# A change to a kernel

A Trainium2 kernel in raw Bass. Each change is traced through the code before it is run; then its result is given, and at the end why.

## The inputs

From the reference program:

~~~python
kernel_name = 'mk_seq_preln_d1_jaxref_r8_9bf31f'
~~~

The reference program's inputs, by name, type and shape:

~~~text
L0_attn_hidden_states: float32 [8, 512, 128]
L0_attn_Wq: float32 [128, 512]
L0_attn_Wk: float32 [128, 512]
L0_attn_Wv: float32 [128, 512]
L0_attn_Wbeta: float32 [128, 64]
L0_attn_Wtg: float32 [128, 64]
L0_attn_mode_logits: float32 [8, 8]
L0_attn_log_decay: float32 [8, 8]
L0_attn_omega_log_scale: float32 [8, 8]
L0_attn_Wg: float32 [128, 512]
L0_attn_Wo: float32 [512, 128]
L0_ffn_gate_w: float32 [8, 128]
L0_ffn_w13_weight: float32 [8, 512, 128]
L0_ffn_w2_weight: float32 [8, 128, 256]
~~~

## The kernel

This version passes the check below. Parts that the changes do not touch are left out, as marked.

~~~python
from contextlib import ExitStack
import concourse.bass as bass
from concourse import mybir
F32 = mybir.dt.float32
ALU = mybir.AluOpType
ACT = mybir.ActivationFunctionType
AX_X = mybir.AxisListType.X
B, T, D = 8, 512, 128
H, DK, DV, M = 8, 64, 64, 8
HALF = DK // 2
C = 32
NC = T // C
SPAN = 64
SUPER = T // SPAN
NSEQ = H * B
NT = T // 128
PAIRS = M // 2
# ... lines 18 to 20 left out
HM = H * M
E_X, GROUPS, INTER = 8, 4, 256
# ... lines 23 to 48 left out
def program(nc, x, Wq, Wk, Wv, Wbeta, Wtg, mode_logits, log_decay, omega_log, Wg, Wo, gate_w, w13, w2,
            c_mat, c_pos, c_col, c_small, out):
    def dram(name, shape):
        return nc.dram_tensor(name, shape, F32, kind="Internal").ap()
    KQ_s = dram("KQ_s", (H, B, 128, NT, 2 * WIN))
    V_s = dram("V_s", (H, B, SPAN, SUPER, DV))
    G_s = dram("G_s", (H, B, 2, M, T))
    EG_s = dram("EG_s", (H, B, M, T))
    COL_s = dram("COL_s", (H, B, 128, 3, PAIRS, SUPER))
# ... lines 58 to 60 left out
    with ExitStack() as whole:
# ... lines 62 to 68 left out
        ident = keep("ident", [128, 128])
        prepare(nc, sems, fresh, x, Wq, Wk, Wv, Wbeta, Wtg, mode_logits, log_decay, omega_log,
                c_mat, c_pos, c_col, ident, XN_s, KQ_s, V_s, G_s, EG_s, COL_s, TAB_s)
        recurrence(nc, sems, fresh, c_mat, ident, KQ_s, V_s, G_s, EG_s, COL_s, TAB_s, O_s)
        experts(nc, sems, fresh, x, Wg, Wo, gate_w, w13, w2, c_small, ident, XN_s, O_s, out)
def prepare(nc, sems, fresh, x, Wq, Wk, Wv, Wbeta, Wtg, mode_logits, log_decay, omega_log,
            c_mat, c_pos, c_col, ident, XN_s, KQ_s, V_s, G_s, EG_s, COL_s, TAB_s):
    with ExitStack() as ctx:
# ... lines 77 to 87 left out
        with nc.Block() as block:
            @block.sync
            def _(sp):
                sp.dma_start(ident[:, :], c_mat[0]).then_inc(loaded, 16)
# ... lines 92 to 127 left out
        project(nc, sems, fresh, x, wq, wk, wv, wbt, rho, tri, ones_c, ident, XN_s, raw, KQ_s, V_s, G_s, EG_s)
        with ExitStack() as part:
            cols = part.enter_context(nc.sbuf_tensor("cols", [128, NSEQ, 3, PAIRS, SUPER], F32))
            with nc.Block() as block:
# ... lines 132 to 144 left out
                def _(act):
                    move(act.copy, exp_out, 1)
# ... lines 147 to 158 left out
def project(nc, sems, fresh, x, wq, wk, wv, wbt, rho, tri, ones_c, ident, XN_s, raw, KQ_s, V_s, G_s, EG_s):
    with ExitStack() as ctx:
# ... lines 161 to 177 left out
        ex = sb("ex", [128, NT, HM])
        gt, gt2, egt = sb("gt", [HM, T]), sb("gt2", [HM, T]), sb("egt", [HM, T])
        bank = [ps(f"bank{i}", [128, 512]) for i in range(8)]
        (loaded, dve_s, act_s, pool_s, std_in, std_out, xn_done, xt_done, xt_copied, proj, freed_q, freed_k,
         freed_v, freed_z, logs_in, logs_out, g_done, sums, exp_in, exp_out, gt_done, scaled, put, k_done) = sems[:24]
        DVE_BEFORE, DVE_TILE = 7, 2
        with nc.Fori(0, B) as b:
            with nc.Block() as block:
# ... lines 186 to 209 left out
                def _(pe):
                    pe.wait_ge(xn_done, 1)
                    for i in range(NT):
                        last = pe.transpose(bank[0][:, 128 * i:128 * i + 128], xs[:, i, :], ident[:, :])
                    last.then_inc(xt_done, 1)
# ... lines 215 to 239 left out
                def _(act):
# ... lines 241 to 243 left out
                    act.wait_ge(xt_done, 1)
                    act.copy(xT[:, :], bank[0][:, :]).then_inc(xt_copied, 1)
                    for i in range(NT):
# ... lines 247 to 250 left out
                        act.copy(qk[:, 0, i, :], bank[o][:, :]).then_inc(freed_q, 1)
                        act.activation(sqq[:, 0, :], bank[o][:, :], ACT.Square).then_inc(freed_q, 1)
                        act.copy(qk[:, 1, i, :], bank[o + 1][:, :])\
                           .then_inc(act_s, 1)
                        act.activation(sqq[:, 1, :], bank[o + 1][:, :], ACT.Square).then_inc(freed_k, 1)
                        act.copy(vv[:, i, :, :], bank[o + 2][:, :].rearrange("p (h d) -> p h d", h=H)).then_inc(freed_v, 1)
# ... lines 257 to 264 left out
                    act.copy(gt[:, :], bank[2][0:HM, :]).then_inc(gt_done, 1)
                    act.wait_ge(gt_done, 1)
                    act.activation(egt[:, :], gt[:, :], ACT.Exp).then_inc(gt_done, 1)
                    act.copy(gt2[:, :].rearrange("m (c d i) -> m c d i", d=2, i=C),
                             bcast(gt[:, :].rearrange("m (c d i) -> m c d i", d=2, i=C)[:, :, 1, :], 2, 2)).then_inc(gt_done, 1)
                    act.wait_ge(exp_in, 1)
                    act.activation(ex[:, :, :], raw[:, 1, bass.ds(b * NT, NT), :], ACT.Exp).then_inc(exp_out, 1)
# ... lines 272 to 275 left out
                def _(dve):
# ... lines 277 to 331 left out
                    v.link(dve.tensor_scalar(raw[:, 1, here, :], ex[:, :, :], -1.0, None, ALU.mult))
# ... lines 333 to 403 left out
def recurrence(nc, sems, fresh, c_mat, ident, KQ_s, V_s, G_s, EG_s, COL_s, TAB_s, O_s):
    GROUP = SUPER // 2
    with ExitStack() as ctx:
# ... lines 407 to 411 left out
        Qd = sb("Qd", [128, 2, PAIRS, T])
        KD = sb("KD", [128, 2, PAIRS, SUPER, DK])
        SC = sb("SC", [128, 3, PAIRS, SUPER, SPAN])
        DB = sb("DB", [128, PAIRS, SUPER, SPAN])
        XO, TM = sb("XO", [128, PAIRS, SUPER, C]), sb("TM", [128, PAIRS, SUPER, C])
        XN, ZM = sb("XN", [128, PAIRS, SUPER, SPAN]), sb("ZM", [128, PAIRS, SUPER, SPAN])
        V = sb("V", [128, 2, SUPER, DV])
        col = sb("col", [128, 2, 3, PAIRS, SUPER])
        decay = sb("decay", [128, 2, PAIRS, SUPER])
# ... lines 421 to 425 left out
        AL, XL, EL = sb("AL", [128, C, C]), sb("XL", [128, C, C]), sb("EL", [128, C * C // 4])
        below = sb("below", [128, SPAN])
        S = sb("S", [128, 2, PAIRS, DV])
        Sdec = sb("Sdec", [128, PAIRS, DV])
        R, W = sb("R", [128, PAIRS, DV]), sb("W", [128, PAIRS, DV])
# ... lines 431 to 436 left out
        (l_win, l_gr, l_eg, l_col, l_v, l_tab, pe_t, act_t, rot_k, rot_q, pe_s, d_ready, d_exp, scored,
         dve_s, qd_done, xt_done, pe_kd, kd_done, pe_m, act_m, pe_r, act_r, pe_w, act_w, pe_f, act_f,
         s_dec, pe_o, act_o, stored, l_const) = sems[:32]
        with nc.Block() as block:
            @block.sync
            def _(sp):
                sp.dma_start(below[:, :], c_mat[3, :, 0:SPAN]).then_inc(l_const, 16)
                sp.wait_ge(l_const, 16)
            @block.vector
            def _(dve):
# ... lines 447 to 449 left out
                for e in range(2):
                    rows = slice(64 * e + C, 64 * e + SPAN)
                    dve.tensor_copy(ZM[rows, :, :, C:], bcast(bcast(ident[rows, rows], 1, SUPER), 1, PAIRS)).then_inc(dve_s, 1)
                dve.wait_ge(dve_s, 8)
        fresh()
        RUNS, WRITES = SUPER, SUPER - 1
        def emit(n0, h0, odd, steps, first=False):
            sets = 1 if first else 0
            def here(eng, sem, dmas, k):
                if k or first:
                    eng.wait_ge(sem, 16 * dmas * (k + 1 if first else k))
            def parts(k):
                return (odd + k) % 2, (odd + k + 1) % 2
            def keys_and_queries(par):
                return slice(0, 3, 2) if par == 0 else slice(1, 3)
            def both_scores(par):
                return slice(0, 2) if par == 0 else slice(0, 3, 2)
            with nc.Block() as block:
                @block.sync
                def _(sp):
                    def load_win(n):
                        sp.dma_start(win[:, :, :], KQ_s.rearrange("h b p i e -> (h b) p i e")[bass.ds(n, 1)].rearrange("a p i e -> p (a i) e")).then_inc(l_win, 16)
                    def load_eg(n, slot):
                        for e in range(2):
                            sp.dma_start(EG[64 * e:64 * e + 64, slot],
                                         EG_s.rearrange("h b m t -> (h b) m t")[bass.ds(n, 1), e::2, :].broadcast_to([64, PAIRS, T])).then_inc(l_eg, 16)
                    def load_g(n):
                        for e in range(2):
                            for u in range(2):
                                at = 64 * e + C * u
                                sp.dma_start(DB[at:at + C].rearrange("p a c i -> p a (c i)"),
                                             G_s.rearrange("h b u m t -> (h b) u m t")[bass.ds(n, 1), u, e::2, :].broadcast_to([C, PAIRS, T])).then_inc(l_gr, 16)
                    def load_tab(h, ks):
                        for k in ks:
                            sp.dma_start(tab[:, k], TAB_s[bass.ds(h, 1), k].rearrange("a p b t -> (a p) b t")).then_inc(l_tab, 16)
                    if first:
                        load_win(n0 + 1)
                        load_tab(h0, range(4))
                        load_g(n0 + 1)
                        load_eg(n0 + 1, (odd + 1) % 2)
                    ran = prepared = loads = 0
                    for k, (runs, prepares, more) in enumerate(steps):
                        now, par = parts(k)
                        if prepares:
                            if k:
                                sp.wait_ge(pe_o, RUNS * k)
                            n = n0 + (k + 1)
                            sp.dma_start(col[:, par], COL_s.rearrange("h b p k a c -> (h b) p k a c")[bass.ds(n, 1)].rearrange("a p k b c -> (a p) k b c")).then_inc(l_col, 16)
                            for e in range(2):
                                sp.dma_start(V[64 * e:64 * e + 64, par],
                                             V_s.rearrange("h b t c e -> (h b) t c e")[bass.ds(n, 1)].rearrange("a t c e -> (a t) c e")).then_inc(l_v, 16)
                            prepared += 1
                        if more:
# ... lines 503 to 516 stand in the diff
                            loads += 1
                        if runs:
                            sp.wait_ge(act_o, k + 1)
                            sp.dma_start(O_s[bass.ds(n0 + k, 1)].rearrange("a (i p) v -> p (a i) v", p=128), O[:, k % 2]).then_inc(stored, 16)
                            ran += 1
                    if ran:
                        sp.wait_ge(stored, 16 * ran)
                    for sem, dmas in ((l_win, 1), (l_gr, 4), (l_eg, 2)):
                        if loads + sets:
                            sp.wait_ge(sem, 16 * dmas * (loads + sets))
                    if prepared:
                        sp.wait_ge(l_v, 32 * prepared)
                        sp.wait_ge(l_col, 16 * prepared)
                    if first or any(more and k == 6 for k, (_, _, more) in enumerate(steps)):
                        sp.wait_ge(l_tab, 64)
                @block.scalar
                def _(act):
                    token_rows = PR[0][:, :].rearrange("p (z a f) -> p z a f", z=2, a=PAIRS)
                    for k, (runs, prepares, more) in enumerate(steps):
# ... lines 536 to 546 stand in the diff
                        def first_block(e):
                            rows = slice(64 * e, 64 * e + C)
                            act.copy(XN[rows, :, :, 0:C], XO[rows, :, :, :]).then_inc(act_m, 1)
                        def transposed(sets, r):
                            act.wait_ge(pe_t, 4 * sets + r + 1)
                            if r == 0 and (k or runs or sets):
                                act.wait_ge(rot_k, NT * (k + 1))
                                act.wait_ge(rot_q, NT * (k + 1))
                            act.copy(kqT[:, r, :], PR[1][:, :]).then_inc(act_t, 1)
                        def exponential(c):
                            if c == 0:
                                act.wait_ge(d_ready, k + 1)
                                act.wait_ge(l_col, 16 * (k + 1))
                            for p in range(PAIRS):
                                last = act.activation(DB[:, p, c, :], DB[:, p, c, :], ACT.Exp, bias=col[:, par, 0, p, c:c + 1])
                            last.then_inc(d_exp, 1)
                        def token_keys(c):
                            if c % 2 == 0:
                                act.wait_ge(pe_kd, GROUP * k + c // 2 + 1)
                            for p in range(PAIRS):
                                last = act.activation(KD[:, par, p, c, :], token_rows[:, c % 2, p, :], ACT.Copy,
                                                      scale=col[:, par, 2, p, c:c + 1])
                            last.then_inc(kd_done, 1)
                        if first and k == 0:
                            for r in range(4):
# ... lines 572 to 592 stand in the diff
                        else:
                            plan = ACT_PLACES if prepares else [1] + [0] * (2 * SUPER - 1)
                            for c in range(SUPER):
                                if c:
                                    act.wait_ge(pe_r, WRITES * k + c)
                                    if c == 1 and k:
                                        act.wait_ge(l_col, 16 * k)
                                        act.wait_ge(qd_done, 5 * k)
                                    for p in range(PAIRS):
                                        last = act.activation(R[:, p, :], KS[:, 0, p, :], ACT.Copy, scale=col[:, now, 1, p, c:c + 1])
                                    last.then_inc(act_r, 1)
                                    if c < WRITES:
                                        for p in range(PAIRS):
                                            last = act.activation(Sdec[:, p, :], S[:, c % 2, p, :], ACT.Copy, scale=decay[:, now, p, c:c + 1])
                                        last.then_inc(s_dec, 1)
# ... lines 608 to 620 stand in the diff
                            act.copy(O[:, k % 2], OB[:, :, :]).then_inc(act_o, 1)
                            for job in jobs:
                                job()
                @block.vector
                def _(dve):
                    v = Chain(dve, dve_s)
                    for k, (runs, prepares, _) in enumerate(steps):
                        now, par = parts(k)
                        if not prepares:
                            continue
                        def only_below():
                            here(dve, l_gr, 4, k)
                            every = DB[:, :, :, :].rearrange("p a c i -> p (a c) i")
                            dve.tensor_tensor(every, every, bcast(below[:, :], 1, PAIRS * SUPER), ALU.add).then_inc(d_ready, 1)
                        def products(query, i):
                            t = slice(128 * i, 128 * i + 128)
                            plane = 2 if query else par
                            if i == 0:
                                if first or k == 7:
                                    dve.wait_ge(l_tab, 64)
                                if k + sets:
                                    dve.wait_ge(act_t, 4 * (k + sets))
                                if k:
                                    dve.wait_ge(pe_o, RUNS * k)
                                    dve.wait_ge(qd_done, 5 * k)
                                    dve.wait_ge(scored, SUPER * k)
                            at = 2 if query else 0
                            v(dve.tensor_tensor(tmpv[:, query], tab[:, at, :, t], bcast(kqT[:, at, t], 1, PAIRS), ALU.mult))
                            v(dve.tensor_tensor(KP[:, plane, :, t], tab[:, at + 1, :, t], bcast(kqT[:, at + 1, t], 1, PAIRS), ALU.mult))
                            marks[query] = v.n
                        def total(query, i):
                            t = slice(128 * i, 128 * i + 128)
                            plane = 2 if query else par
                            v.wait(marks[query])
                            dve.tensor_tensor(KP[:, plane, :, t], KP[:, plane, :, t], tmpv[:, query], ALU.add).then_inc(rot_q if query else rot_k, 1)
                        def rotate(i):
                            if i:
                                dve.wait_ge(rot_k, NT * k + i)
                            products(0, i)
                            if i:
                                dve.wait_ge(rot_q, NT * k + i)
                            products(1, i)
                            total(0, i)
                            total(1, i)
                        marks = [0, 0]
                        def decayed_q():
                            here(dve, l_eg, 2, k)
                            dve.tensor_copy(decay[:, par], EG[:, par, :, SPAN - 1::SPAN]).then_inc(qd_done, 1)
                            dve.wait_ge(rot_q, NT * (k + 1))
                            for i in range(NT):
                                t = slice(128 * i, 128 * i + 128)
                                dve.tensor_tensor(Qd[:, par, :, t], EG[:, par, :, t], KP[:, 2, :, t], ALU.mult).then_inc(qd_done, 1)
                        def take_scores(c):
                            dve.wait_ge(pe_s, SUPER * k + c + 1)
                            dve.wait_ge(d_exp, SUPER * k + c + 1)
                            dve.tensor_tensor(SC[:, both_scores(par), :, c, :],
                                              SP[c % 3][:, :].rearrange("p (a z i) -> p z a i", a=PAIRS, z=2),
                                              bcast(DB[:, :, c, :], 1, 2), ALU.mult).then_inc(scored, 1)
                        def to_lanes():
                            dve.wait_ge(scored, SUPER * (k + 1))
                            v(dve.transpose(AL[:, :, :], SC[:, 0, :, :, 0:C].rearrange("p a c i -> p i (a c)")))
                            v.link(dve.memset(XL[:, :, :], 0.0))
                            v.link(dve.memset(XL[:, :, :].rearrange("p i j -> p (i j)")[:, ::C + 1], 1.0))
                        def eliminate(r):
                            rows, done = C - 1 - r, r + 1
                            e = EL[:, 0:rows * done].rearrange("p (i j) -> p i j", i=rows)
                            v.link(dve.tensor_tensor(e, bcast(AL[:, r + 1:, r], 2, done), bcast(XL[:, r, 0:done], 1, rows), ALU.mult))
# ... lines 688 to 696 stand in the diff
                        rotate(2)
                        take_scores(0)
                        take_scores(1)
                        rotate(3)
                        take_scores(2)
                        take_scores(3)
                        decayed_q()
                        for c in range(4, SUPER):
                            take_scores(c)
                        to_lanes()
                        for r in range(C - 1):
                            eliminate(r)
                        from_lanes()
                @block.tensor
                def _(pe):
                    wins = turned = 0
                    token_rows = PR[0][:, :].rearrange("p (z a f) -> p z a f", z=2, a=PAIRS)
                    for k, (runs, prepares, more) in enumerate(steps):
                        now, par = parts(k)
                        def transposes(sets, r):
                            if r == 0:
# ... lines 718 to 724 stand in the diff
                                pe.wait_ge(act_t, 4 * sets + r)
                            off = WIN * (r // 2) + HALF * (r % 2)
                            for i in range(NT):
                                for e in range(2):
                                    last = pe.matmul(PR[1][64 * e:64 * e + 64, 128 * i:128 * i + 128], win[:, i, off:off + DK],
                                                     ident[:, :], start=True, stop=True)
# ... lines 731 to 745 stand in the diff
                                    for e in range(2):
# ... lines 747 to 754 stand in the diff
                            last.then_inc(pe_m, 1)
                        def scores(c):
                            i = c // 2
                            pe.wait_ge(rot_k, NT * k + i + 1)
                            pe.wait_ge(rot_q, NT * k + i + 1)
                            if c >= 3:
                                pe.wait_ge(scored, SUPER * k + c - 2)
                            elif k:
                                pe.wait_ge(scored, SUPER * k)
                            kq, t0, t1 = keys_and_queries(par), SPAN * c, SPAN * c + C
                            out = SP[c % 3][:, :].rearrange("p (a g i) -> p a g i", a=PAIRS, i=C)
                            for p in range(PAIRS):
                                for e in range(2):
                                    f = slice(64 * e, 64 * e + 64)
                                    pe.matmul(out[64 * e:64 * e + C, p].rearrange("p (z u) i -> p z (u i)", z=2), KP[f, par, p, t0:t1],
                                              KP[f, kq, p, t0:t0 + SPAN], start=True, stop=True)
                                for e in range(2):
                                    f = slice(64 * e, 64 * e + 64)
                                    last = pe.matmul(out[64 * e + C:64 * e + SPAN, p, 0::3, :], KP[f, par, p, t1:t1 + C],
                                                     KP[f, kq, p, t1:t1 + C], start=True, stop=True)
                            last.then_inc(pe_s, 1)
                        def token_keys(c2):
                            pe.wait_ge(rot_k, NT * k + c2 + 1)
# ... lines 778 to 784 stand in the diff
                                    for e in range(2):
                                        f = slice(64 * e, 64 * e + 64)
                                        last = pe.matmul(token_rows[f, z, p, :], KP[f, par, p, t0:t0 + SPAN], ident[f, f], start=True, stop=True)
                            last.then_inc(pe_kd, 1)
                        def read_state(c):
                            pe.wait_ge(act_f, WRITES * k + c)
                            for p in range(PAIRS):
                                for e in range(2):
                                    f = slice(64 * e, 64 * e + 64)
                                    last = pe.matmul(KS[f, 0, p, :], KP[f, now, p, SPAN * c:SPAN * c + SPAN], S[f, c % 2, p, :], start=True, stop=True)
                            last.then_inc(pe_r, 1)
                        def solve_values(c):
# ... lines 797 to 803 stand in the diff
                                    last = pe.matmul(WP[f, 0, p, :], XN[f, p, c, :], V[f, now, c, :], start=(p == 0), stop=(c == 0 and p == PAIRS - 1))
                            if c == 0:
                                last.then_inc(pe_w, 1)
                        def solve_reads(c):
                            pe.wait_ge(act_r, WRITES * k + c)
                            for p in range(PAIRS):
                                for e in range(2):
                                    f = slice(64 * e, 64 * e + 64)
                                    last = pe.matmul(WP[f, 0, p, :], XN[f, p, c, :], R[f, p, :], start=False, stop=(p == PAIRS - 1))
                            last.then_inc(pe_w, 1)
                        def keep_state(c):
                            pe.wait_ge(s_dec, (WRITES - 1) * k + c)
                            pe.matmul(KS[:, 1].rearrange("p a v -> p (a v)"), ident[:, :], Sdec[:, :, :].rearrange("p a v -> p (a v)"),
                                      start=True, stop=False)
                        def write_state(c):
                            if c == 0 and k:
                                pe.wait_ge(kd_done, SUPER * k)
                            for p in range(PAIRS):
                                for e in range(2):
                                    f = slice(64 * e, 64 * e + 64)
                                    last = pe.matmul(KS[f, 1, p, :], KD[f, now, p, c, :], W[f, p, :], start=(c == 0 and p == 0), stop=(p == PAIRS - 1))
# ... lines 825 to 861 stand in the diff
                        else:
# ... lines 863 to 889 stand in the diff
        emit(NSEQ - B, H - 1, 0, [(True, True, k < B - 2) for k in range(B - 1)] + [(True, False, False)])
def experts(nc, sems, fresh, x, Wg, Wo, gate_w, w13, w2, c_small, ident, XN_s, O_s, out):
    KT = H * DV // 128
    IC = 2 * INTER // 128
    with ExitStack() as ctx:
        def sb(name, shape):
            return ctx.enter_context(nc.sbuf_tensor("moe_" + name, shape, F32))
        def ps(name, shape):
            return ctx.enter_context(nc.psum_tensor("moe_" + name, shape, F32))
        wg, wo = sb("wg", [128, H * DV]), sb("wo", [128, KT, D])
        gw, gwT = sb("gw", [E_X, D]), sb("gwT", [D, E_X])
        w13T = sb("w13T", [D, E_X, IC, 128])
        w2T = sb("w2T", [128, E_X, INTER // 128, D])
        earlier = sb("earlier", [128, E_X, E_X])
        earlier_g = sb("earlier_g", [128, GROUPS, GROUPS])
        bank = [ps(f"ebank{i}", [128, 512]) for i in range(8)]
        sm = sems
        with ExitStack() as part:
            nat13 = part.enter_context(nc.sbuf_tensor("nat13", [128, E_X, IC, D], F32))
            nat2 = part.enter_context(nc.sbuf_tensor("nat2", [D, E_X, INTER], F32))
            loaded, turned, copied = sm[:3]
            with nc.Block() as block:
                @block.sync
                def _(sp):
                    sp.dma_start(wg[:, :], Wg).then_inc(loaded, 16)
                    sp.dma_start(wo[:, :, :], Wo.rearrange("(k p) n -> p k n", p=128)).then_inc(loaded, 16)
                    sp.dma_start(gw[:, :], gate_w).then_inc(loaded, 16)
                    sp.dma_start(nat13[:, :, :, :], w13.rearrange("e (i p) d -> p e i d", p=128)).then_inc(loaded, 16)
                    sp.dma_start(nat2[:, :, :], w2.rearrange("e d i -> d e i")).then_inc(loaded, 16)
                    sp.dma_start(earlier[:, :, :].rearrange("p a b -> p (a b)"),
                                 c_small[1:2, 0:64].broadcast_to([128, 64])).then_inc(loaded, 16)
                    sp.dma_start(earlier_g[:, :, :].rearrange("p a b -> p (a b)"),
                                 c_small[1:2, 64:80].broadcast_to([128, 16])).then_inc(loaded, 16)
                    sp.wait_ge(loaded, 7 * 16)
                @block.tensor
                def _(pe):
                    pe.wait_ge(loaded, 7 * 16)
                    pe.transpose(bank[0][:, 0:E_X], gw[:, :], ident[0:E_X, 0:E_X]).then_inc(turned, 1)
                    for e in range(E_X):
                        if e:
                            pe.wait_ge(copied, 1 + 2 * e)
                        for i in range(IC):
                            last = pe.transpose(bank[1][:, 128 * i:128 * i + 128], nat13[:, e, i, :], ident[:, :])
                        last.then_inc(turned, 1)
                        for i in range(INTER // 128):
                            last = pe.transpose(bank[2][:, 128 * i:128 * i + 128], nat2[:, e, 128 * i:128 * i + 128], ident[:, :])
                        last.then_inc(turned, 1)
                @block.vector
                def _(dve):
                    dve.wait_ge(turned, 1)
                    dve.tensor_copy(gwT[:, :], bank[0][:, 0:E_X]).then_inc(copied, 1)
                    for e in range(E_X):
# ... lines 942 to 956 left out
        sc = sb("sc", [128, NT, E_X])
# ... lines 958 to 968 left out
        with nc.Fori(0, B) as b:
            with nc.Block() as block:
# ... lines 971 to 981 left out
                def _(pe):
# ... lines 983 to 985 left out
                    for k in range(KT):
                        for i in range(NT):
                            pe.wait_ge(gated, i + 1)
                            last = pe.transpose(bank[4 + k][:, 128 * i:128 * i + 128], o[:, i, 128 * k:128 * k + 128], ident[:, :])
# ... lines 990 to 997 left out
                    for i in range(NT):
                        last = pe.transpose(bank[1][:, 128 * i:128 * i + 128], xn[:, i, :], ident[:, :])
# ... lines 1000 to 1027 left out
                def _(act):
# ... lines 1029 to 1031 left out
                    for k in range(KT):
                        act.wait_ge(pe_to, k + 1)
                        act.copy(oT[:, k, :], bank[4 + k][:, :]).then_inc(oT_s, 1)
# ... lines 1035 to 1037 left out
                    act.copy(x2T[:, :], bank[1][:, :]).then_inc(x2_s, 1)
                    act.wait_ge(e_in, 1)
                    act.activation(sc[:, :, :], sc[:, :, :], ACT.Exp).then_inc(e_out, 1)
# ... lines 1041 to 1047 left out
                def _(dve):
# ... lines 1049 to 1069 left out
                    dve.tensor_tensor(sc[:, :, :], raw, bcast(red[:, :], 2, E_X), ALU.subtract).then_inc(e_in, 1)
                    dve.wait_ge(e_out, 1)
                    v.link(dve.tensor_reduce(red[:, :], sc[:, :, :], AX_X, ALU.add))
                    v.link(dve.reciprocal(red[:, :], red[:, :]))
                    v.link(dve.tensor_tensor(sc[:, :, :], sc[:, :, :], bcast(red[:, :], 2, E_X), ALU.mult))
                    per = E_X // GROUPS
                    v.link(dve.tensor_tensor(grp[:, :, :], sc[:, :, 0::per], sc[:, :, 1::per], ALU.max))
                    def ranks(values, n, to, one, two, first_wins):
                        for i in range(NT):
                            other = bcast(values[:, i, :], 1, n)
                            own = bcast(values[:, i, :], 2, n)
                            v(dve.tensor_tensor(one[:, i], other, own, ALU.is_equal))
                            v(dve.tensor_tensor(two[:, i], other, own, ALU.is_gt))
                        v.wait()
                        for i in range(NT):
                            v(dve.tensor_tensor(one[:, i], one[:, i], first_wins[:, :, :], ALU.mult))
                        v.wait()
                        v.link(dve.tensor_tensor(one[:, :, :, :], one[:, :, :, :], two[:, :, :, :], ALU.add))
                        v.link(dve.tensor_reduce(to[:, :, :], one[:, :, :, :], AX_X, ALU.add))
                    ranks(grp, GROUPS, rank_g, cg, cg2, earlier_g)
                    v.link(dve.tensor_scalar(rank_g[:, :, :], rank_g[:, :, :], 2.0, None, ALU.is_lt))
                    for j in range(per):
                        v(dve.tensor_tensor(sc[:, :, j::per], sc[:, :, j::per], rank_g[:, :, :], ALU.mult))
                    v.wait()
                    ranks(sc, E_X, rank, ce, ce2, earlier)
                    v.link(dve.tensor_scalar(rank[:, :, :], rank[:, :, :], 2.0, None, ALU.is_lt))
                    v.link(dve.tensor_tensor(comb[:, :, :], sc[:, :, :], rank[:, :, :], ALU.mult))
# ... lines 1097 to 1122 left out
def _constants(np):
    f = np.float32
    at = np.arange(128)
    same = (at[:, None] // SPAN) == (at[None, :] // SPAN)
# ... lines 1127 to 1132 left out
    mat[3, :, C:2 * C] = np.where((at % SPAN >= C)[:, None], below, 0.0)
# ... lines 1134 to 1142 left out
def kernel(**inputs):
# ... lines 1144 to 1149 left out
    for name, a in {**given, **_constants(_np)}.items():
        arrays[f"in_{name}_dram"] = a
        args.append(nc.dram_tensor(f"in_{name}_dram", a.shape, mybir.dt.from_np(a.dtype), kind="ExternalInput").ap())
# ... lines 1153 to 1156 left out
~~~

## The check

Each version is built for the chip and then run in the instruction-level simulator with its race detector on. The run must end, and the outputs must be finite and agree with the reference within bounds. A version can fail by a data race, a semaphore race, a deadlock, NaN or inf, wrong values, a read of memory that it has not written, or a refusal by the build. The simulator fills memory that was never written with NaN and refuses most reads of bytes that still belong to an earlier tile.

## Change 1, to the kernel above

~~~diff
--- before.py
+++ after.py
@@ -503,14 +503,14 @@
                             n = n0 + (k + 2)
                             sp.wait_ge(scored, SUPER * (k + 1))
                             load_g(n)
+                            if k + sets:
+                                sp.wait_ge(pe_t, 4 * (k + sets))
+                            load_win(n)
                             if k == 6:
                                 sp.wait_ge(rot_k, NT * (k + 1))
                                 load_tab(h0 + 1, (0, 1))
                                 sp.wait_ge(rot_q, NT * (k + 1))
                                 load_tab(h0 + 1, (2, 3))
-                            if k + sets:
-                                sp.wait_ge(pe_t, 4 * (k + sets))
-                            load_win(n)
                             if k:
                                 sp.wait_ge(qd_done, 5 * k)
                             load_eg(n, now)
@@ -536,11 +536,9 @@
                         now, par = parts(k)
                         def merged(m, g):
                             cs = slice(GROUP * g, GROUP * g + GROUP)
-                            act.wait_ge(pe_m, 6 * k + 2 * m + g + 1)
+                            act.wait_ge(pe_m, 4 * k + 2 * m + g + 1)
                             got = PR[g][:, :].rearrange("p (a c i) -> p a c i", a=PAIRS, c=GROUP)
                             if m == 0:
-                                act.copy(TM[:, :, cs, :], got).then_inc(act_m, 1)
-                            elif m == 1:
                                 act.activation(ZM[:, :, cs, 0:C], got, ACT.Copy, scale=-1.0).then_inc(act_m, 1)
                             else:
                                 act.copy(XN[:, :, cs, C:], got).then_inc(act_m, 1)
@@ -572,21 +570,24 @@
                                 transposed(0, r)
                         if runs:
                             if k:
-                                act.wait_ge(xt_done, k)
-                            for m in range(3):
-                                merged(m, 0)
-                                if m < 2:
-                                    merged(m, 1)
-                                    first_block(m)
-                        jobs = [lambda: merged(2, 1)] if runs else []
+                                act.wait_ge(xt_done, 2 * k)
+                            first_block(0)
+                            merged(0, 0)
+                            first_block(1)
+                            merged(0, 1)
+                            if prepares:
+                                exponential(0)
+                            merged(1, 0)
+                            if prepares:
+                                exponential(1)
+                                exponential(2)
+                        jobs = [lambda: merged(1, 1)] if runs else []
                         if prepares:
-                            ex = [lambda c=c: exponential(c) for c in range(SUPER)]
+                            ex = [lambda c=c: exponential(c) for c in range(3 if runs else 0, SUPER)]
                             keys = [lambda c=c: token_keys(c) for c in range(SUPER)]
-                            jobs += ex
-                            for r in range(4):
-                                jobs += keys[2 * r:2 * r + 2]
-                                if more:
-                                    jobs.append(lambda r=r: transposed(k + sets, r))
+                            turn = [lambda r=r: transposed(k + sets, r) for r in range(4 if more else 0)]
+                            jobs += ex[0:2] + keys[0:1] + ex[2:] + keys[1:3] + turn[0:1] + keys[3:4] + turn[1:2]
+                            jobs += keys[4:6] + turn[2:3] + keys[6:8] + turn[3:4]
                         if not runs:
                             for job in jobs:
                                 job()
@@ -608,13 +609,15 @@
                                 act.wait_ge(pe_w, RUNS * k + c + 1)
                                 act.copy(W[:, :, :], WP[:, 0]).then_inc(act_w, 1)
                                 for _ in range(plan[2 * c]):
-                                    jobs.pop(0)()
+                                    if jobs:
+                                        jobs.pop(0)()
                                 if c < WRITES:
                                     act.wait_ge(pe_f, WRITES * k + c + 1)
                                     act.copy(S[:, (c + 1) % 2], KS[:, 1]).then_inc(act_f, 1)
                                     act.wait_ge(act_f, WRITES * k + c + 1)
                                 for _ in range(plan[2 * c + 1]):
-                                    jobs.pop(0)()
+                                    if jobs:
+                                        jobs.pop(0)()
                             act.wait_ge(pe_o, RUNS * (k + 1))
                             if k >= 2:
                                 act.wait_ge(stored, 16 * (k - 1))
@@ -688,9 +691,10 @@
                             v.link(dve.tensor_tensor(XL[:, r + 1:, 0:done], XL[:, r + 1:, 0:done], e, ALU.subtract))
                         def from_lanes():
                             if runs:
-                                dve.wait_ge(act_m, 8 * (k + 1))
+                                dve.wait_ge(act_m, 6 * (k + 1))
+                            dve.transpose(TM[:, :, :, :].rearrange("p a c i -> p i (a c)"), XL[:, :, :].rearrange("p i j -> p j i")).then_inc(xt_done, 1)
                             dve.transpose(XO[:, :, :, :].rearrange("p a c i -> p i (a c)"), XL[:, :, :]).then_inc(xt_done, 1)
-                            dve.wait_ge(xt_done, k + 1)
+                            dve.wait_ge(xt_done, 2 * k + 2)
                         only_below()
                         rotate(0)
                         rotate(1)
@@ -718,7 +722,7 @@
                                 if wins:
                                     pe.wait_ge(l_win, 16 * wins)
                                 if runs:
-                                    pe.wait_ge(act_m, 8 * (k + 1))
+                                    pe.wait_ge(act_m, 6 * (k + 1))
                                 elif sets:
                                     pe.wait_ge(act_t, 4 * sets)
                             else:
@@ -731,15 +735,15 @@
                             last.then_inc(pe_t, 1)
                         def merge(m, g):
                             if m == 0 and k:
-                                pe.wait_ge(xt_done, k)
+                                pe.wait_ge(xt_done, 2 * k - 1)
                                 if g == 0:
                                     pe.wait_ge(kd_done, SUPER * k)
                                 else:
                                     pe.wait_ge(act_t, 4 * turned)
                             if m == 1:
-                                pe.wait_ge(act_m, 8 * k + 1 + g)
-                            if m == 2:
-                                pe.wait_ge(act_m, 8 * k + 4 + g)
+                                pe.wait_ge(act_m, 6 * k + 2 + 2 * g)
+                                if g == 0 and k:
+                                    pe.wait_ge(xt_done, 2 * k)
                             for p in range(PAIRS):
                                 for c4 in range(GROUP):
                                     c, at = GROUP * g + c4, C * (GROUP * p + c4)
@@ -747,8 +751,6 @@
                                         one, two = slice(64 * e, 64 * e + C), slice(64 * e + C, 64 * e + SPAN)
                                         to = PR[g][:, at:at + C]
                                         if m == 0:
-                                            last = pe.matmul(to[one], XO[one, p, c, :], ident[one, one], start=True, stop=True)
-                                        elif m == 1:
                                             last = pe.matmul(to[two], SC[one, 0, p, c, C:], TM[one, p, c, :], start=True, stop=True)
                                         else:
                                             last = pe.matmul(to[64 * e:64 * e + SPAN], ZM[two, p, c, :], XO[two, p, c, :], start=True, stop=True)
@@ -778,7 +780,7 @@
                             if c2:
                                 pe.wait_ge(kd_done, 2 * (GROUP * k + c2))
                             elif runs:
-                                pe.wait_ge(act_m, 8 * k + 7)
+                                pe.wait_ge(act_m, 6 * k + 5)
                             for z in range(2):
                                 t0 = SPAN * (2 * c2 + z)
                                 for p in range(PAIRS):
@@ -797,7 +799,7 @@
                             if c == 0 and k:
                                 pe.wait_ge(l_v, 32 * k)
                             if c % GROUP == 0:
-                                pe.wait_ge(act_m, 8 * k + 7 + c // GROUP)
+                                pe.wait_ge(act_m, 6 * k + 5 + c // GROUP)
                             for p in range(PAIRS):
                                 for e in range(2):
                                     f = slice(64 * e, 64 * e + 64)
@@ -825,37 +827,33 @@
                             last.then_inc(pe_f, 1)
                         def place(c):
                             return OB[64 * (c % 2):64 * (c % 2) + 64, c // 2, :]
-                        def output_of_state(c):
+                        def from_within(c, p):
+                            return pe.matmul(place(c), SC[:, 1 + now, p, c, :], W[:, p, :], start=(c == 0 and p == 0), stop=(p == PAIRS - 1))
+                        def outputs(c):
                             if c == 1 and k:
                                 pe.wait_ge(qd_done, 5 * k)
-                            for p in range(PAIRS):
-                                pe.matmul(place(c), Qd[:, now, p, SPAN * c:SPAN * c + SPAN], S[:, c % 2, p, :], start=(p == 0), stop=False)
-                        def output_within(c):
-                            if c == 0 and k:
                                 pe.wait_ge(act_o, k)
                             for p in range(PAIRS):
-                                last = pe.matmul(place(c), SC[:, 1 + now, p, c, :], W[:, p, :], start=(c == 0 and p == 0), stop=(p == PAIRS - 1))
+                                last = from_within(c - 1, p)
+                                if c < SUPER:
+                                    pe.matmul(place(c), Qd[:, now, p, SPAN * c:SPAN * c + SPAN], S[:, c % 2, p, :], start=(p == 0), stop=False)
                             last.then_inc(pe_o, 1)
                         if first and k == 0:
                             wins += 1
                             for r in range(4):
                                 transposes(0, r)
                         if runs:
-                            for m in range(3):
-                                merge(m, 0)
-                                if m < 2:
-                                    merge(m, 1)
-                        jobs = [lambda: merge(2, 1)] if runs else []
+                            merge(0, 0)
+                            merge(0, 1)
+                            merge(1, 0)
+                        jobs = [lambda: merge(1, 1)] if runs else []
                         if prepares:
                             sc = [lambda c=c: scores(c) for c in range(SUPER)]
                             kd = [lambda c=c: token_keys(c) for c in range(GROUP)]
-                            jobs = sc[0:1] + jobs + sc[1:]
                             wins += more
                             turned += more
-                            for r in range(4):
-                                jobs += kd[r:r + 1]
-                                if more:
-                                    jobs.append(lambda r=r: transposes(k + sets, r))
+                            turn = [lambda r=r: transposes(k + sets, r) for r in range(4 if more else 0)]
+                            jobs = sc[0:1] + jobs + sc[1:3] + kd[0:1] + sc[3:] + kd[1:2] + turn[0:2] + kd[2:3] + turn[2:3] + kd[3:4] + turn[3:4]
                         if not runs:
                             for job in jobs:
                                 job()
@@ -863,27 +861,30 @@
                             plan = PE_PLACES if prepares else [0, 1] + [0] * (2 * SUPER - 2)
                             for c in range(SUPER):
                                 if c:
+                                    solve_values(c)
                                     read_state(c)
+                                    outputs(c)
                                 for _ in range(plan[2 * c]):
-                                    jobs.pop(0)()
-                                if c:
-                                    output_of_state(c)
-                                solve_values(c)
-                                if c:
+                                    if jobs:
+                                        jobs.pop(0)()
+                                if c == 0:
+                                    solve_values(c)
+                                else:
                                     solve_reads(c)
                                     if c < WRITES:
                                         keep_state(c)
                                 for _ in range(plan[2 * c + 1]):
-                                    jobs.pop(0)()
+                                    if jobs:
+                                        jobs.pop(0)()
                                 pe.wait_ge(act_w, RUNS * k + c + 1)
                                 if c < WRITES:
                                     write_state(c)
-                                output_within(c)
+                            outputs(SUPER)
                             for job in jobs:
                                 job()
             fresh()
-        PE_PLACES = [1, 2, 1, 0, 1, 1, 1, 1, 1, 0, 0, 1, 0, 1, 0, 1]
-        ACT_PLACES = [1, 2, 0, 2, 0, 2, 0, 2, 0, 0, 0, 2, 0, 1, 2, 0]
+        PE_PLACES = [1, 2, 1, 1, 1, 1, 1, 1, 1, 0, 1, 1, 1, 0, 1, 1]
+        ACT_PLACES = [1, 1, 0, 1, 1, 1, 1, 1, 1, 0, 1, 1, 1, 1, 2, 0]
         emit(-1, 0, 1, [(False, True, True)], first=True)
         with nc.Fori(0, H - 1) as r:
             emit(r * B, r, 0, [(True, True, True)] * B)
~~~

### Trace

1. The hunks, in order.
   - SP: `load_win` and its `pe_t` wait move ahead of the `k == 6` table loads (win, l_win).
   - ACT `merged`: 4 `pe_m` counts a step; the PSUM-to-TM copy goes; m is 0 or 1 (ZM, XN, PR).
   - ACT lists: `first_block` first, exponentials 0 to 2 early, `jobs` reordered (act_m, d_exp, kd_done, act_t).
   - ACT pops are guarded by `if jobs`.
   - DVE `from_lanes`: a second transpose writes TM; xt_done counts 2 a step, and the act_m threshold becomes 6.
   - PE `transposes`, `merge`, `token_keys`, `solve_values`: thresholds 8k become 6k, and the XO-to-TM matmul goes.
   - PE outputs: `outputs(c)` replaces two functions (OB, pe_o), and its list is reordered.
   - PE loop: `solve_values` moves before `read_state`; PE_PLACES and ACT_PLACES change.

2. SP move. At step k `load_win` still waits `pe_t >= 4*(k + sets)`, so the previous transposes have finished reading `win`. The table loads keep their rot_k and rot_q waits. This hunk closes on its own lines.

3. TM by transpose: is it the same matrix? The old matmul gave TM[i, ac, j] = XO[j, ac, i] = XL[ac, i, j]. The new input view is `"p i j -> p j i"`; block j turns [ac, i] into [i, ac], again XL[ac, i, j]. Both operands are in SBUF with 32 by 32 blocks, and `to_lanes` already feeds a strided input. For k > 0, `merge(0, ...)` waits `2 * k - 1`, which is the TM increment of step k-1; `merge(1, 0)` and ACT wait `2 * k`. The overwrite of TM and XO waits `act_m 6 * (k + 1)`, after every merge and first_block.

4. act_m order within a step: first_block(0) 1, merged(0,0) 2, first_block(1) 3, merged(0,1) 4, merged(1,0) 5, merged(1,1) 6. `merge(1, g)` waits 6k+2+2g, namely 2 and 4; token_keys and solve_values wait 5, and the second half waits 6. All agree. Is the earlier `first_block(0)` write to XN safe against the last step's solves? ACT ended that step with `act.wait_ge(pe_o, RUNS * (k + 1))`, and matmuls complete in program order, as the Trainium skill's TensorE page states. That covers the solve reads.

5. ZM now copies PR rows `one`, which merge 0 no longer writes. The first emit filled all of PR[0] through token_rows and all of PR[1] through the transposes, so the rows are written and finite. Only `ZM[two]` is read back.

6. Output groups share the OB bank. `place(c)` and `place(c-1)` lie in different 64-row halves. The Trainium skill's PSUM page says a first matmul clears written bits only over the quadrants that it writes, so `start` for c does not disturb the open group c-1. Group c-2 in the same half was finished by `outputs(c-1)`. W is overwritten only after pe_w of `solve_reads(c)`, issued after `outputs(c)`. Eight increments of pe_o a step remain.

7. `solve_values(c)` now precedes `read_state(c)`. WP was freed by `pe.wait_ge(act_w, ...)` at the end of c-1. S for `outputs(c)` is covered by the act_f wait in `read_state(c)`.

8. Placement with `more` true. PE pops by index: sc0 | merge11, sc1 | sc2 | kd0 | sc3 | sc4 | sc5 | sc6 | sc7 | none | kd1 | turn0 | turn1 | none | kd2 | turn2, leaving kd3 and turn3. ACT pops: merged11 | exp3 | none | exp4 | keys0 | exp5 | exp6 | exp7 | keys1 | none | keys2 | turn0 | keys3 | turn1 | keys4, keys5 | none, with turn2, keys6, keys7, turn3 left. kd1 at c=5 needs keys0 and keys1, done by c=4. turn0 needs l_win, behind scored 8(k+1); exp7 at c=3 and sc7 at c=4 allow that. kd2 at c=7 needs keys3, done at ACT c=6. The leftovers alternate without a cycle.

9. Does the same pair of place lists hold when `more` is false? The last call is `[(True, True, k < B - 2) for k in range(B - 1)]` with B = 8, so k=6 has runs and prepares true and more false. `turn` is then empty on both engines, and every later job slides forward.
   - PE list: sc0, merge11, sc1, sc2, kd0, sc3 to sc7, kd1, kd2, kd3 (13 jobs). PE_PLACES sums to 10 by index 8, so index 10 pops kd1, index 11 pops kd2 and index 12 pops kd3.
   - ACT list: merged11, exp3, exp4, keys0, exp5 to exp7, keys1, keys2, keys3, then keys4 to keys7 (14 jobs). ACT_PLACES sums to 8 by index 8, so index 10 pops keys2, index 11 keys3, index 12 keys4.

10. Follow c=5 of k=6. PE at index 10 issues kd1: `kd_done >= 2*(24+1) = 50` is met by keys0 and keys1. It then issues `solve_reads(5)` and `keep_state(5)`. At index 11 PE enters kd2, which waits `kd_done >= 2 * (GROUP * k + c2)` = 2*(24+2) = 52, that is, keys0 to keys3.
    ACT at c=5 gets pe_w, copies W and runs keys2 at index 10 (kd_done 51). It then stops at `act.wait_ge(pe_f, WRITES * k + c + 1)` = 48, because 5 < WRITES. keys3 sits at index 11, after that wait.
    pe_f reaches 48 only from `write_state(5)`, which PE issues after its index 11 loop, hence after kd2. PE waits for keys3 and ACT waits for write_state(5).

11. Can another increment break the cycle? kd_done is raised once per ACT `token_keys(c)` and nowhere else in the printed lines; pe_f is raised by `write_state`. Neither engine passes its own wait. The old lists put kd2 at index 15 (c=7, no pe_f wait) and keys3 at index 14, so the same short step ran there. The new `if jobs` guards only protect against an empty list, and the jobs here are present.

12. The first emit (no runs) has no pe_f chain, and keys0 finds kd0 after sc2, so it completes. The looped emits have `more` true and fit step 8. The data paths of steps 2 to 7 hold. The fault that remains is certain on every schedule: in the final emit, step k=6, chunk 5, TensorE waits for kd_done 52 while ScalarE waits for pe_f 48. The forecast is a deadlock.

Verdict before the run: it deadlocks (chance of passing: 3 in 100).

### Result

The version deadlocked.

~~~text
DeadlockException: Deadlock detected!
simulate(): machine quiescent with 52 timeline(s) still parked — deadlock:
  core 0 I-11234: parked on SemWait { wait: SyncWait { sync_type: semaphore, id: 129, ant_name: Some("phase_29"), wait_mode: sem_ge_imm, wait_value: Some(7), wait_reg: None }, receive_overhead_ns: 0 }
  core 0 I-12526: parked on SemWait { wait: SyncWait { sync_type: semaphore, id: 125, ant_name: Some("phase_25"), wait_mode: sem_ge_imm, wait_value: Some(48), wait_reg: None }, receive_overhead_ns: 8 }
[cut]
~~~

## Trying a fix

Step 10 found this fault: phase_25 at 48 is ScalarE's pe_f wait at k=6, c=5, and phase_29 at 7 is SP's act_o wait behind it. The rest is cut. Empty turn slots must keep their places on both engines, so the tested placement also holds without more.

~~~diff
--- before.py
+++ after.py
@@ -586,5 +586,5 @@
                             ex = [lambda c=c: exponential(c) for c in range(3 if runs else 0, SUPER)]
                             keys = [lambda c=c: token_keys(c) for c in range(SUPER)]
-                            turn = [lambda r=r: transposed(k + sets, r) for r in range(4 if more else 0)]
+                            turn = [(lambda r=r: transposed(k + sets, r)) if more else (lambda: None) for r in range(4)]
                             jobs += ex[0:2] + keys[0:1] + ex[2:] + keys[1:3] + turn[0:1] + keys[3:4] + turn[1:2]
                             jobs += keys[4:6] + turn[2:3] + keys[6:8] + turn[3:4]
@@ -853,5 +853,5 @@
                             wins += more
                             turned += more
-                            turn = [lambda r=r: transposes(k + sets, r) for r in range(4 if more else 0)]
+                            turn = [(lambda r=r: transposes(k + sets, r)) if more else (lambda: None) for r in range(4)]
                             jobs = sc[0:1] + jobs + sc[1:3] + kd[0:1] + sc[3:] + kd[1:2] + turn[0:2] + kd[2:3] + turn[2:3] + kd[3:4] + turn[3:4]
                         if not runs:
~~~

With four placeholders, kd2 returns to index 14 at c=7 and keys3 runs at index 12 at c=6, so write_state(5) no longer stands behind keys3. No semaphore count changes, and the empty jobs neither wait nor increment. PR[1] is reused at k=7 after solve_values(4) has waited for act_m 42. The remaining risk is a race or wrong value that only step k=7 or the code after it exposes; that risk looks small. Chance of passing: 88 in 100.

The patched version passed the check.

The run confirms that the final `emit` now ends with no race reported and with outputs in bounds; the patched version was not run on a chip. The patch cures the fault and keeps the rest of the change. It gives up only the earlier slots that keys and kd took at the short step. Separate place lists for `more` false would also serve. By the lists, either line alone would still block; neither was run alone. The forecast's "only step k=7 or the code after it exposes" leaves out chunks 5 to 7 of k=6.

## Why change 1 failed

Two in-order job lists that are popped by position must agree around the waits between their engines, for every combination of flags that a call passes. The rule comes from the code. Before the change, the short step was protected by the old place lists, which kept the crossing jobs in the last chunk, where ScalarE has no pe_f wait. A chip would hang too: the Trainium skill's hang page lists unsatisfiable semaphore waits as a cause.

The trace in hindsight. The forecast of a deadlock was right, and steps 9 and 10 decided it. Both hold on a recount, and so do the old positions in step 11.

The result settles the doubt over the shortened list. The patched version's pass supports the closures of steps 2 to 7 in the simulator only, since the patch leaves those lines alone. The trace named no second fault, and the run showed none.

To carry over. When two engines pop jobs from positional place lists, rebuild both lists for every flag combination that a call passes, including the last short step, and check each cross-engine wait by slot; a guard against an empty list does not keep the slots aligned.
